# A change to a kernel

A Trainium2 kernel in raw Bass. Each change is traced through the code before it is run; then its result is given, and at the end why.

## The inputs

The reference program's inputs, by name, type and shape:

~~~text
L0_attn_x: float32 [8, 1024, 512]
L0_attn_Wq: float32 [512, 512]
L0_attn_bq: float32 [512]
L0_attn_Wk: float32 [512, 512]
L0_attn_bk: float32 [512]
L0_attn_Wv: float32 [512, 512]
L0_attn_bv: float32 [512]
L0_attn_q_conv: float32 [512, 4]
L0_attn_k_conv: float32 [512, 4]
L0_attn_v_conv: float32 [512, 4]
L0_attn_Wa: float32 [512, 16]
L0_attn_ba: float32 [16]
L0_attn_Wb: float32 [512, 16]
L0_attn_bb: float32 [16]
L0_attn_Wg: float32 [512, 512]
L0_attn_bg: float32 [512]
L0_attn_gn_scale: float32 [512]
L0_attn_gn_bias: float32 [512]
L0_attn_Wo: float32 [512, 512]
L0_attn_bo: float32 [512]
L0_ffn_W_r: float32 [512, 512]
L0_ffn_W_k: float32 [512, 512]
L0_ffn_W_v: float32 [512, 512]
L0_ffn_mu_r: float32 [512]
L0_ffn_mu_k: float32 [512]
~~~

## The kernel

This version passes the check below. Parts that the changes do not touch are left out, as marked.

~~~python
from contextlib import ExitStack
import concourse.bass as bass
from concourse import mybir
F32 = mybir.dt.float32
F32R = mybir.dt.float32r
ALU = mybir.AluOpType
ACT = mybir.ActivationFunctionType
P = 128
C = 512
KT = C // P
B, S = 8, 1024
TOK = 512
NT = B * S // TOK
TPB = S // TOK
H, HD = 16, 32
HG = P // HD
# ... lines 17 to 19 left out
TAPS = 4
LN_EPS = 1e-5
NQ, NK_, NV, NA, NB = range(5)
def split_weight(nc, dve, staged, hi, lo, done):
    nc.vector.tensor_copy(hi, staged).then_inc(done[0], 1)
    done[1] += 1
    dve.wait_ge(done[0], done[1])
    nc.vector.tensor_tensor(lo, staged, hi.bitcast(F32), ALU.subtract).then_inc(done[0], 1)
    done[1] += 1
def product(nc, out, w_hi, w_lo, m, x_hi, x_lo, width=P, tiles=range(KT)):
    terms = [(w, x) for w, x in ((w_hi, x_hi), (w_hi, x_lo), (w_lo, x_hi))]
    last = None
    for k in tiles:
        for n, (w, x) in enumerate(terms):
            last = nc.tensor.matmul(out, w[:, k, m * width:(m + 1) * width], x[:, k, :],
                                    start=(k == 0 and n == 0), stop=(k == KT - 1 and n == 2))
    return last
# ... lines 37 to 41 left out
def ffn_phase(nc, tag, src, dst, w_dram, mu_dram):
    with ExitStack() as ctx:
        def sb(name, shape, dt=F32):
            return ctx.enter_context(nc.sbuf_tensor(f"{tag}_{name}", shape, dt))
        def sem(name):
            return nc.alloc_semaphore(f"{tag}_{name}")
# ... lines 48 to 58 left out
        gate = sb("gate", [P, KT, TOK])
# ... lines 60 to 64 left out
        half = sb("half", [P, 2, TOK])
# ... lines 66 to 71 left out
        ps_mean = ctx.enter_context(nc.psum_tensor(f"{tag}_mean", [P, TOK], F32))
        ps_rstd = ctx.enter_context(nc.psum_tensor(f"{tag}_rstd", [P, TOK], F32))
        ring = [ctx.enter_context(nc.psum_tensor(f"{tag}_ring{n}", [P, TOK], F32)) for n in range(6)]
        w_loaded, w_split, consts = sem("w_loaded"), sem("w_split"), sem("consts")
        x_loaded, xres_loaded, stored = sem("x_loaded"), sem("xres_loaded"), sem("stored")
# ... lines 77 to 82 left out
        gated, relued, act_sq, act_high, act_low = sem("gated"), sem("relued"), sem("act_sq"), sem("act_high"), sem("act_low")
# ... lines 84 to 87 left out
        def _(sp):
# ... lines 89 to 92 left out
            def load_x(t):
                sp.wait_ge(centred, t)
                sp.dma_start(x[:], src[t, :, :, :]).then_inc(x_loaded, 16)
            def slot(t, ahead):
                sp.wait_ge(out_ready, t)
                sp.dma_start(xres[:], src[t, :, :, :]).then_inc(xres_loaded, 16)
                if ahead:
                    load_x(t + 2)
                sp.wait_ge(out_ready, t + 1)
                sp.dma_start(dst[t, :, :, :], out[:]).then_inc(stored, 16)
# ... lines 103 to 109 left out
        def _(dve):
# ... lines 111 to 119 left out
            count = [w_split, 0]
# ... lines 121 to 133 left out
            def mixes(t, n, nth):
                for k in range(KT):
                    last = nc.vector.scalar_tensor_tensor(
# ... lines 137 to 165 left out
            def slot(t, ahead):
                if ahead:
                    centre(t + 1)
                mix_rest(t, "k", 1)
                if ahead:
                    deviations(t + 1)
                    normalise(t + 1)
                act_rest(t, 0)
                if ahead:
                    differ(t + 1)
                act_rest(t, 1)
                if ahead:
                    mixes(t + 1, "r", 0)
                act_rest(t, 2)
                act_rest(t, 3)
                if ahead:
                    mix_rest(t + 1, "r", 0)
                if ahead == 2:
                    sums(t + 2)
                if ahead:
                    mixes(t + 1, "k", 1)
                for m in range(KT):
                    dve.wait_ge(v_done, KT * t + m + 1)
                    dve.wait_ge(gated, KT * t + m + 1)
                    nc.vector.scalar_tensor_tensor(out=gate[:, m, :], in0=ring[(8 + m) % 6][:], scalar=0.5,
                                                   in1=gate[:, m, :], op0=ALU.mult, op1=ALU.mult).then_inc(v_used, 1)
# ... lines 192 to 206 left out
        def _(pool):
# ... lines 208 to 212 left out
            def slot(t, more):
                if more:
                    squares(t + 1)
                pool.wait_ge(xres_loaded, 16 * t + 16)
                pool.wait_ge(stored, 16 * t)
                for m in range(KT):
                    pool.wait_ge(v_used, KT * t + m + 1)
                    last = nc.gpsimd.tensor_tensor(out[:, m, :], gate[:, m, :], xres[:, m, :], ALU.add)
                last.then_inc(out_ready, 1)
# ... lines 222 to 227 left out
        def _(act):
# ... lines 229 to 234 left out
            def high(t, n, nth):
# ... lines 236 to 252 left out
            def slot(t, more):
                if more:
                    square(t + 1)
                for m in range(3):
                    gates(t, m)
                gates(t, 3)
                if more:
                    deviation(t + 1)
                activated(t, 0)
                activated(t, 1)
                activated(t, 2)
                activated(t, 3)
                if more:
                    high(t + 1, "r", 0)
                if more:
                    high(t + 1, "k", 1)
# ... lines 269 to 277 left out
        def _(pe):
# ... lines 279 to 281 left out
            def var(t):
                pe.wait_ge(summed2, t + 1)
                for j in range(KT):
                    last = nc.tensor.matmul(ps_mean[:, j:j + 1], sum2[:, j * P:(j + 1) * P], mean_w[:, 0:1], start=(j == 0),
# ... lines 286 to 291 left out
            def project(t, n, nth, m, done):
                if m == 0:
                    pe.wait_ge(mix_low, 2 * t + nth + 1)
                if nth == 0:
                    if m == 0:
                        pe.wait_ge(relued, KT * t)
                    if m == 2:
                        pe.wait_ge(v_used, KT * t)
                elif m == 2:
                    pe.wait_ge(gated, KT * t + 2)
                product(nc, ring[(4 * nth + m) % 6][:], *W[n], m, mix_h[n], mix_l[n]).then_inc(done, 1)
            def slot(t, more):
                if more:
                    mean(t + 1)
                for m in range(KT):
                    project(t, "r", 0, m, r_done)
                project(t, "k", 1, 0, k_done)
                if more:
                    var(t + 1)
                project(t, "k", 1, 1, k_done)
                if more:
                    spread_rstd(t + 1)
                for m in range(2, KT):
                    project(t, "k", 1, m, k_done)
                pe.wait_ge(gated, KT * t + KT)
                pe.wait_ge(relued, KT * t + 2)
                for k in range(2):
                    pe.wait_ge(act_low, KT * t + k + 1)
                    for m in range(KT):
                        product(nc, ring[(8 + m) % 6][:], *W["v"], m, act_h, act_l, tiles=(k,))
                pe.wait_ge(act_low, KT * t + KT)
                for m in range(KT):
                    product(nc, ring[(8 + m) % 6][:], *W["v"], m, act_h, act_l, tiles=(2, 3)).then_inc(v_done, 1)
# ... lines 325 to 332 left out
def attn_in_phase(nc, tag, src, streams, gate_dram, w_dram, wab_dram, bias_dram, ab_bias_dram, conv_dram):
    with ExitStack() as ctx:
        def sb(name, shape, dt=F32):
            return ctx.enter_context(nc.sbuf_tensor(f"{tag}_{name}", shape, dt))
        def pb(name):
            return ctx.enter_context(nc.psum_tensor(f"{tag}_ps_{name}", [P, TOK], F32))
        def sem(name):
            return nc.alloc_semaphore(f"{tag}_{name}")
        W = {n: (sb(f"w{n}h", [P, KT, C], F32R), sb(f"w{n}l", [P, KT, C], F32R)) for n in "qkvg"}
        wab_h, wab_l = sb("wab_h", [P, KT, P], F32R), sb("wab_l", [P, KT, P], F32R)
        bias = sb("bias", [P, 4, KT])
# ... lines 344 to 354 left out
        half, half2 = sb("half", [P, 2, TOK]), sb("half2", [P, 2, TOK])
# ... lines 356 to 367 left out
        gate = sb("gate", [P, KT, TOK])
# ... lines 369 to 371 left out
        ring = [pb(f"ring{n}") for n in range(4)]
        w_loaded, w_split, padded_w = sem("w_loaded"), sem("w_split"), sem("padded_w")
        consts_pool, sel_step, ready = sem("consts_pool"), sem("sel_step"), sem("ready")
        x_loaded, stored, gate_stored = sem("x_loaded"), sem("stored"), sem("gate_stored")
# ... lines 376 to 383 left out
        q_squared, heads_summed, rooted = sem("q_squared"), sem("heads_summed"), sem("rooted")
        rows_step = sem("rows_step")
        ring_act, ring_dve, gate_ready = sem("ring_act"), sem("ring_dve"), sem("gate_ready")
        D_STEPS, D_UNITS, P_STEPS, P_UNITS = TAPS + 1, 8, 2 * TAPS, 4
# ... lines 388 to 396 left out
        def _(sp):
# ... lines 398 to 405 left out
            def load_x(t):
                sp.wait_ge(centred, t)
                sp.dma_start(x[:], src[t, :, :, :]).then_inc(x_loaded, 16)
            def slot(t, ahead):
                if ahead:
                    load_x(t + 2)
                sp.wait_ge(gate_ready, KT * t + KT)
                sp.dma_start(gate_dram[t, :, :, :], gate[:]).then_inc(gate_stored, 16)
                sp.wait_ge(ring_act, 8 * t + 8)
                sp.wait_ge(ring_dve, 8 * t + 8)
                sp.dma_start(streams[bass.ds(t * CPT, CPT), :, :].rearrange("c p f -> p c f"),
                             buf[:].rearrange("p c s g i -> p c (s g i)")).then_inc(stored, 16)
# ... lines 418 to 425 left out
        def _(dve):
# ... lines 427 to 439 left out
            count = [w_split, 1]
# ... lines 441 to 455 left out
            def deviations(t):
# ... lines 457 to 461 left out
                nc.vector.tensor_tensor(rstd_diag[:], ident[:].unsqueeze(1).to_broadcast([P, KT, P]),
                                        rstd_tok[:].unsqueeze(2).to_broadcast([P, KT, P]), ALU.mult).then_inc(diagonal, 1)
            def normalise(t):
                dve.wait_ge(spread_done, t + 1)
                nc.vector.tensor_tensor(xc[:], xc[:], ps_rstd[:].unsqueeze(1).to_broadcast([P, KT, TOK]),
                                        ALU.mult).then_inc(norm_step, 1)
            def low(t):
                dve.wait_ge(x_high, t + 1)
                nc.vector.tensor_tensor(xl[:], xc[:], xh[:].bitcast(F32), ALU.subtract).then_inc(x_low, 1)
            def mask_tails(t):
                dve.wait_ge(conv_step, D_STEPS * D_UNITS * t)
                dve.wait_ge(pool_conv, P_STEPS * P_UNITS * t)
                nc.vector.tensor_tensor(tail[:].unsqueeze(1), tail[:].unsqueeze(1), start_mask[:, bass.ds(t, 1), :, :],
                                        ALU.mult).then_inc(tails_masked, 1)
                dve.wait_ge(tails_masked, t + 1)
            def convolve(t, u):
                pad, out = padded[u % 3], conv[u % 3]
                at = D_STEPS * (D_UNITS * t + dve_unit(u))
                dve.wait_ge(biased, 12 * t + u + 1)
                nc.vector.tensor_copy(pad[:, 0:TAPS - 1], tail[:, u, :]).then_inc(conv_step, 1)
                dve.wait_ge(conv_step, at + 1)
                nc.vector.tensor_copy(tail[:, u, :], pad[:, TOK:TOK + TAPS - 1]).then_inc(conv_step, 1)
                for n in range(TAPS - 1):
                    dve.wait_ge(conv_step, at + 2 + n)
                    nc.vector.scalar_tensor_tensor(out=out[:], in0=pad[:, n:n + TOK], scalar=taps[:, u // KT, u % KT, n:n + 1],
                                                   in1=out[:], op0=ALU.mult, op1=ALU.add).then_inc(conv_step, 1)
            def norms(t):
                dve.wait_ge(rooted, t + 1)
# ... lines 490 to 496 left out
                nc.vector.tensor_tensor(rows_l[0:4 * H, :], rows[0:4 * H, :], rows_h[0:4 * H, :].bitcast(F32),
                                        ALU.subtract).then_inc(rows_step, 1)
            def slot(t, ahead):
                mask_tails(t)
                if ahead:
                    centre(t + 1)
                for u in range(12):
                    if u % 3 < 2:
                        convolve(t, u)
                if ahead:
                    deviations(t + 1)
                norms(t)
                if ahead:
                    normalise(t + 1)
                for n in range(2 * KT):
                    if ahead and n == 2:
                        low(t + 1)
                    dve.wait_ge(group_done, 32 * t + 16 + 2 * n + 2)
                    j, g = divmod(n, KT)
                    view = buf[:, :, j, g, :]
                    nc.vector.tensor_tensor(view, view, ring[(2 * n + 1) % 4][:].rearrange("p (c i) -> p c i", i=CH),
                                            ALU.mult).then_inc(ring_dve, 1)
                if ahead == 2:
                    sums(t + 2)
# ... lines 521 to 525 left out
            low(0)
            sums(1)
            with dve.Fori(0, NT - 2) as t:
                slot(t, 2)
            slot(NT - 2, 1)
            slot(NT - 1, 0)
        @block.gpsimd
        def _(pool):
# ... lines 534 to 543 left out
            for n in range(4 * KT):
                nc.gpsimd.memset(spread_f[:], 0.0).then_inc(sel_step, 1)
                pool.wait_ge(sel_step, 3 * n + 4)
                view = spread_f[:].rearrange("p (h d) -> p h d", h=HG)
                nc.gpsimd.affine_select(out=view, in_=view, compare_op=ALU.not_equal, fill=1.0, base=-HG * n,
                                        pattern=[[-1, HG], [0, HD]], channel_multiplier=1).then_inc(sel_step, 1)
                pool.wait_ge(sel_step, 3 * n + 5)
                last = nc.gpsimd.tensor_copy(spread[:, n, :], spread_f[:])
                last.then_inc(sel_step, 1)
                pool.wait_ge(sel_step, 3 * n + 6)
            nc.gpsimd.memset(half2[:, 0, 0:1], 0.0).then_inc(consts_pool, 1)
            def squares(t):
                pool.wait_ge(squared, t + 1)
                nc.gpsimd.tensor_tensor(half2[:], gate[:, 0:2, :], gate[:, 2:4, :], ALU.add).then_inc(halved2, 1)
                pool.wait_ge(halved2, t + 1)
                nc.gpsimd.tensor_tensor(sum2[:], half2[:, 0, :], half2[:, 1, :], ALU.add).then_inc(summed2, 1)
            def convolve(t, u):
                at = P_STEPS * (P_UNITS * t + u // 3)
                pad, out = padded[2], conv[2]
                def turn():
                    pool.sem_inc(pool_turns, 1)
# ... lines 565 to 567 left out
                pool.wait_ge(pool_conv, at + 1)
                turn()
                nc.gpsimd.tensor_copy(tail[:, u, :], pad[:, TOK:TOK + TAPS - 1]).then_inc(pool_conv, 1)
                for n in range(TAPS - 1):
                    pool.wait_ge(pool_conv, at + 2 + 2 * n)
                    turn()
                    nc.gpsimd.tensor_scalar(term[:], pad[:, n:n + TOK], taps[:, u // KT, u % KT, n:n + 1], 1.0,
                                            ALU.mult, ALU.mult).then_inc(pool_conv, 1)
                    pool.wait_ge(pool_conv, at + 3 + 2 * n)
                    nc.gpsimd.tensor_tensor(out[:], out[:], term[:], ALU.add).then_inc(pool_conv, 1)
            def slot(t, more):
                pool.wait_ge(tails_masked, t + 1)
                convolve(t, 2)
                if more:
                    squares(t + 1)
                for u in (5, 8, 11):
                    convolve(t, u)
            squares(0)
            with pool.Fori(0, NT - 1) as t:
                slot(t, True)
            slot(NT - 1, False)
        @block.scalar
        def _(act):
            def square(t):
                act.wait_ge(centred, t + 1)
                nc.scalar.activation(gate[:], xc[:], ACT.Square).then_inc(squared, 1)
# ... lines 594 to 596 left out
            def high(t):
                act.wait_ge(norm_step, t + 1)
                nc.scalar.activation(xh[:], xc[:], ACT.Copy).then_inc(x_high, 1)
            def shift(t, u):
# ... lines 601 to 603 left out
                nc.scalar.activation(padded[u % 3][:, TAPS - 1:], ring[u % 4][:], ACT.Identity,
                                     bias=bias[:, u // KT, u % KT:u % KT + 1])
# ... lines 606 to 609 left out
                nc.scalar.activation(conv[u % 3][:], ring[u % 4][:], ACT.Identity, bias=bias_tap[:, u:u + 1],
                                     scale=taps[:, u // KT, u % KT, TAPS - 1:TAPS]).then_inc(biased, 1)
            def silu(t, u):
                j, m = divmod(u, KT)
                wait_convolved(act, t, u)
                if u == 0:
                    act.wait_ge(stored, 16 * t)
                view = buf[:, :, j, m, :]
                nc.scalar.activation(view, conv[u % 3][:].rearrange("p (c i) -> p c i", i=CH), ACT.Silu).then_inc(silued, 1)
                if j < 2:
# ... lines 620 to 624 left out
                    nc.scalar.activation(sq[:, u % 4, :].rearrange("p (c i) -> p c i", i=CH), view,
                                         ACT.Square).then_inc(q_squared, 1)
            def rows_copy(t, n):
                act.wait_ge(group_done, 32 * t + 16 + 2 * n + 1)
                nc.scalar.activation(buf[:, :, NA + n // KT, n % KT, :],
                                     ring[2 * n % 4][:].rearrange("p (c i) -> p c i", i=CH), ACT.Copy).then_inc(ring_act, 1)
            def slot(t, more):
                act.wait_ge(ab_done, t + 1)
                act.wait_ge(rows_step, 4 * t)
                nc.scalar.activation(rows[0:2 * H, :], ps_rows[0:2 * H, :], ACT.Sigmoid,
                                     bias=ab_bias[0:2 * H, :]).then_inc(sigmoided, 1)
                if more:
                    act.wait_ge(gate_stored, 16 * t)
                    square(t + 1)
                for u in range(12):
                    shift(t, u)
                    if u > 1:
                        silu(t, u - 2)
                if more:
                    deviation(t + 1)
                act.wait_ge(heads_summed, 8 * t + 8)
                nc.scalar.activation(rows[2 * H:4 * H, :], ps_rows[2 * H:4 * H, :], ACT.Sqrt).then_inc(rooted, 1)
                if more:
                    act.wait_ge(halved2, t + 2)
                act.wait_ge(gate_stored, 16 * t)
                silu(t, 10)
                for m in range(KT):
                    if m == 2:
                        silu(t, 11)
                    act.wait_ge(group_done, 32 * t + 12 + m + 1)
                    nc.scalar.activation(gate[:, m, :], ring[m][:], ACT.Silu, bias=bias[:, 3, m:m + 1]).then_inc(gate_ready, 1)
                rows_copy(t, 0)
                if more:
                    high(t + 1)
                for n in range(1, 2 * KT):
                    rows_copy(t, n)
            act.wait_ge(ready, 1)
# ... lines 662 to 664 left out
            high(0)
            with act.Fori(0, NT - 1) as t:
                slot(t, True)
            slot(NT - 1, False)
        @block.tensor
        def _(pe):
# ... lines 671 to 673 left out
            def var(t):
                pe.wait_ge(summed2, t + 1)
                for j in range(KT):
                    last = nc.tensor.matmul(ps_mean[:, j:j + 1], sum2[:, j * P:(j + 1) * P], mean_w[:, 0:1], start=(j == 0),
                                            stop=True, skip_group_check=True)
                last.then_inc(var_done, 1)
# ... lines 680 to 689 left out
            def slot(t, more):
                if more:
                    mean(t + 1)
                pe.wait_ge(x_low, t + 1)
                pe.wait_ge(rooted, t)
                product(nc, ps_rows[:], wab_h, wab_l, 0, xh, xl).then_inc(ab_done, 1)
                for u in range(16):
                    j, m = divmod(u, KT)
                    if u < 4:
                        if u == 0:
                            pe.wait_ge(ring_dve, 8 * t)
                            pe.wait_ge(ring_act, 8 * t)
                    else:
                        pe.wait_ge(biased, 12 * t + u - 3)
                    product(nc, ring[u % 4][:], *W["qkvg"[j]], m, xh, xl).then_inc(group_done, 1)
                    if 4 <= u < 12:
                        head_sums(t, u - 4)
                    if more and u == 11:
                        var(t + 1)
                    if more and u == 14:
                        spread_rstd(t + 1)
                for n in range(16):
                    if n < 4:
                        pe.wait_ge(gate_ready, 4 * t + n + 1)
                    else:
                        pe.wait_ge((ring_act, ring_dve)[n % 2], 8 * t + n // 2 - 1)
                    if n == 0:
                        pe.wait_ge(rows_step, 4 * t + 4)
                    which = spread[:, n // 2 + n % 2 * 2 * KT, :]
                    nc.tensor.matmul(ring[n % 4][:], which, rows_h[:], start=True, stop=False)
                    nc.tensor.matmul(ring[n % 4][:], which, rows_l[:], start=False, stop=True).then_inc(group_done, 1)
            pe.wait_ge(ready, 1)
# ... lines 722 to 724 left out
            var(0)
            spread_rstd(0)
            with pe.Fori(0, NT - 1) as t:
                slot(t, True)
            slot(NT - 1, False)
DELTA, NOT_FIRST, FIRST, IN_BLOCK, OFF_BLOCK = range(5)
BLOCK = 4
PAIRS = B // 2
# ... lines 733 to 739 left out
def recurrence_phase(nc, tag, streams, masks_dram, o_all):
    with ExitStack() as ctx:
        def sb(name, shape, dt=F32):
            return ctx.enter_context(nc.sbuf_tensor(f"{tag}_{name}", shape, dt))
        def pb(name, width):
            t = ctx.enter_context(nc.psum_tensor(f"{tag}_ps_{name}", [P, G * width * CH], F32))
            return t[:].rearrange("p (g w i) -> p g w i", g=G, i=CH)
        def sem(name):
            return nc.alloc_semaphore(f"{tag}_{name}")
# ... lines 749 to 766 left out
        state = sb("state", [P, B, KT, CH])
# ... lines 768 to 795 left out
        def chunk_rows(p, c):
            return streams.rearrange("(b c) p f -> b c p f", c=NCH)[2 * p:2 * p + 2, bass.ds(c, 1), :, :].rearrange("b c p f -> p (b c) f")
        block = ctx.enter_context(nc.Block())
        @block.sync
        def _(sp):
# ... lines 801 to 813 left out
            with sp.Fori(0, NCH) as c:
# ... lines 815 to 824 left out
        def _(pool):
            mul = ALU.mult
            def scale(m, s, loads):
# ... lines 828 to 850 left out
            def first_inverse(m):
# ... lines 852 to 854 left out
                nc.gpsimd.tensor_tensor(tg[:, 0], masks[:, DELTA, :].rearrange("p (g i) -> p g i", i=CH), a_pair[:, 0],
                                        ALU.subtract).then_inc(t2_ready, 1)
# ... lines 857 to 871 left out
            for m in range(3):
                scale(m, m, 1)
# ... lines 874 to 878 left out
            with pool.Fori(0, NCH) as c:
                for p in range(PAIRS):
                    n = c * PAIRS + p
                    scale(n + 3, (p + 3) % PAIRS, c + (p + 3) // PAIRS + 1)
# ... lines 883 to 887 left out
        def _(dve):
            tr = nc.vector.transpose
            def scans(m, s):
# ... lines 891 to 895 left out
                nc.vector.tensor_tensor_scan(dmat[:].rearrange(flat), decays[:, 0, :], masks[:, DELTA, :], 0.0,
                                             ALU.mult, ALU.add).then_inc(dmat_ready, 1)
# ... lines 898 to 900 left out
                nc.vector.tensor_tensor_scan(gam[s][:].rearrange(flat), decays[:, 0, :], decays[:, 1, :], 0.0,
                                             ALU.mult, ALU.add).then_inc(gam_ready, 1)
                dve.wait_ge(kb_ready, m + 1)
                tr(kb_t[:], kb[:]).then_inc(kbt_ready, 1)
            def triangles(m, s):
# ... lines 906 to 911 left out
                nc.vector.tensor_tensor(a_pair[:], ps_scores[:, :, 1, :].unsqueeze(1).to_broadcast(pair), d_pair[:],
                                        ALU.mult).then_inc(apair_ready, 1)
# ... lines 914 to 916 left out
                nc.vector.tensor_tensor(kwp_next[s][:, 1], ps_scores[:, :, 0, :], dmat[:], ALU.mult).then_inc(pt_ready, 1)
            def inverse(n):
# ... lines 919 to 921 left out
                nc.vector.tensor_tensor(inv_t[:], y2[:], ps_end[:, :, 0, :], ALU.add).then_inc(inv_ready, 1)
            def residual(n, p, loads):
# ... lines 924 to 926 left out
                nc.vector.tensor_tensor(z_t[:].rearrange("p (b g) i -> p b g i", b=2), inb[p][:, :, NV],
                                        ps_chain[:, :, 2, :].rearrange("p (b g) i -> p b g i", b=2),
                                        ALU.subtract).then_inc(zt_ready, 1)
# ... lines 930 to 932 left out
            def after_a(m):
# ... lines 934 to 938 left out
                nc.vector.tensor_tensor(tg[:, 1], a_pair[:, 1], ps_a[:, :, 1, :], ALU.subtract).then_inc(g_ready, 1)
            def after_f(m):
# ... lines 941 to 944 left out
                nc.vector.tensor_tensor(yf[:, 0], tf[:, 0], ps_f[:, :, 0, :], ALU.subtract).then_inc(y1_ready, 1)
                tr(f2_t[:], ps_f[:, :, 1, :]).then_inc(f2t_ready, 1)
            def after_tg(m):
# ... lines 948 to 953 left out
                nc.vector.tensor_tensor(tf[:], tg[:], both(ps_tg), ALU.add).then_inc(tf_ready, 1)
                dve.wait_ge(tf_ready, m + 1)
                tr(f_t[:], tf[:, 1]).then_inc(ft_ready, 1)
            def after_f2(m):
# ... lines 958 to 964 left out
                nc.vector.tensor_tensor(y2[:], yf[:, 0], ps_f2[:, :, 0, :], ALU.add).then_inc(y2_ready, 1)
# ... lines 966 to 970 left out
            def new_state(n, p):
                dve.wait_ge(o_ready, n + 1)
                dve.wait_ge(sdec_ready, n + 1)
                nc.vector.tensor_tensor(state_of(p), s_decayed[:], ps_chain[:, :, 0, :], ALU.add).then_inc(state_ready, 1)
# ... lines 975 to 989 left out
            with dve.Fori(0, NCH) as c:
# ... lines 991 to 1003 left out
        def _(act):
            def f_square(m):
# ... lines 1006 to 1008 left out
                nc.scalar.activation(yf[:, 1], ps_f[:, :, 1, :], ACT.Copy).then_inc(f2_ready, 1)
            def update(n):
                act.wait_ge(solved, n + 1)
                act.wait_ge(wrote, n)
                nc.scalar.activation(u[:], ps_end[:, :, 1, :], ACT.Copy).then_inc(u_ready, 1)
            def output(n, p, c):
                act.wait_ge(wrote, n + 1)
                nc.scalar.activation(o_all[:, 2 * p:2 * p + 2, :, bass.ds(c * CH, CH)],
                                     ps_chain[:, :, 1, :].rearrange("p (b g) i -> p b g i", b=2), ACT.Copy).then_inc(o_ready, 1)
            def write_terms(m, s):
# ... lines 1019 to 1022 left out
                nc.scalar.activation(kwp[:], kwp_next[s][:], ACT.Copy).then_inc(kwp_ready, 1)
            write_terms(0, 0)
            f_square(0)
            with act.Fori(0, NCH) as c:
# ... lines 1027 to 1033 left out
        def _(pe):
            def per_head(out, lhs_t, rhs, done, firsts=(0,)):
                pe.sem_inc(pe_turns, 1)
                for g in range(G):
                    for h in range(HG):
                        rows = slice(h * HD, (h + 1) * HD)
                        last = nc.tensor.matmul(out(rows, g), lhs_t(rows, g), rhs(rows, g), start=g in firsts,
                                                stop=True, skip_group_check=True)
                last.then_inc(done, 1)
# ... lines 1043 to 1081 left out
                per_head(lambda r, g: ps_chain[r, g, 1:3, :], lambda r, g: state_t[r, g, :], lambda r, g: gqk[r, :, g, :],
                         read_done, firsts=(0, KT))
            def solve(n):
                pe.wait_ge(z_ready, n + 1)
                pe.wait_ge(inv_ready, n + 1)
                per_head(lambda r, g: ps_end[r, g, 1, :], lambda r, g: inv_t[r, g, :], lambda r, g: z[r, g, :], solved)
            def into_state(n):
                pe.wait_ge(u_ready, n + 1)
                pe.wait_ge(kwp_ready, n + 1)
                per_head(lambda r, g: ps_chain[r, g, 0:2, :], lambda r, g: u[r, g, :], lambda r, g: kwp[r, :, g, :], wrote,
                         firsts=())
            scores(0)
            a_square(0)
            blocks(0)
            scores(1)
            a_square(1)
            f_square(0)
            blocks(1)
            f_fourth(0)
            with pe.Fori(0, NCH * PAIRS) as n:
                scores(n + 2)
                inverse(n)
                from_state(n)
                a_square(n + 2)
                f_square(n + 1)
                solve(n)
                blocks(n + 2)
                f_fourth(n + 1)
                into_state(n)
def attn_out_phase(nc, tag, o_all, gate_dram, src, dst, wo_dram, vec_dram):
    with ExitStack() as ctx:
        def sb(name, shape, dt=F32):
# ... lines 1114 to 1240 stand in the diff
            nc.gpsimd.memset(head_mean[:], 1.0 / HD).then_inc(pool_step, 1)
            pool.wait_ge(pool_step, 1)
            nc.gpsimd.affine_select(out=view, in_=view, compare_op=ALU.is_ge, fill=0.0, base=0,
                                    pattern=[[-HD, HG], [0, HD]], channel_multiplier=1).then_inc(pool_step, 1)
# ... lines 1245 to 1298 stand in the diff
    gate = nc.dram_tensor("gate", [NT, P, KT, TOK], F32).ap()
    streams = nc.dram_tensor("streams", [B * NCH, P, 5 * KT * CH], F32).ap()
    with nc.cleanup_on_exit():
        ffn_phase(nc, "ffn1", x, x1, ffn_w, ffn_mu)
    with nc.cleanup_on_exit():
        attn_in_phase(nc, "ain", x1, streams, gate, attn_w, wab, attn_bias, ab_bias, taps)
    with nc.sbuf_tensor("o_all", [P, B, KT, S], F32) as o_all:
        with nc.cleanup_on_exit():
            recurrence_phase(nc, "rec", streams, masks, o_all)
        with nc.cleanup_on_exit():
            attn_out_phase(nc, "aout", o_all, gate, x1, x2, wo, out_vec)
    with nc.cleanup_on_exit():
        ffn_phase(nc, "ffn2", x2, out, ffn_w, ffn_mu)
def kernel(**inputs):
    import numpy as np
    import concourse.bacc as bacc
    from concourse.bass_utils import run_bass_kernel_spmd
    a = {name: np.asarray(value) for name, value in inputs.items()}
    attn = {name[len("L0_attn_"):]: value for name, value in a.items() if name.startswith("L0_attn_")}
    ffn = {name[len("L0_ffn_"):]: value for name, value in a.items() if name.startswith("L0_ffn_")}
    def tiles(x):
        return np.ascontiguousarray(x.reshape(NT, TOK, KT, P).transpose(0, 3, 2, 1))
    def weight(w):
        return np.ascontiguousarray(w.reshape(KT, P, -1).transpose(1, 0, 2))
    def vectors(vs):
        return np.ascontiguousarray(np.stack(vs).reshape(len(vs), KT, P).transpose(2, 0, 1))
    arrays = {
        "in_x": tiles(attn["x"].reshape(B * S, C)),
        "in_masks": recurrence_masks(),
        **{f"in_ffn_{n}": weight(ffn[f"W_{n}"].T) for n in "rkv"},
        "in_mu": vectors([ffn["mu_r"], ffn["mu_k"]]),
        **{f"in_w{n}": weight(attn[f"W{n}"]) for n in "qkvg"},
# ... lines 1331 to 1340 left out
    out = nc.dram_tensor("out", [NT, P, KT, TOK], F32, kind="ExternalOutput").ap()
# ... lines 1342 to 1346 left out
    return np.ascontiguousarray(got.transpose(0, 3, 2, 1)).reshape(B, S, C)
~~~

## The check

Each version is built for the chip and then run in the instruction-level simulator with its race detector on. The run must end, and the outputs must be finite and agree with the reference within bounds. A version can fail by a data race, a semaphore race, a deadlock, NaN or inf, wrong values, a read of memory that it has not written, or a refusal by the build. The simulator fills memory that was never written with NaN and refuses most reads of bytes that still belong to an earlier tile.

## Change 1, to the kernel above

~~~diff
--- before.py
+++ after.py
@@ -1114,127 +1114,143 @@
             return ctx.enter_context(nc.sbuf_tensor(f"{tag}_{name}", shape, dt))
         def sem(name):
             return nc.alloc_semaphore(f"{tag}_{name}")
+        RING = 7
+        XS = 6
         w_hi, w_lo = sb("w_hi", [P, KT, C], F32R), sb("w_lo", [P, KT, C], F32R)
-        gated = [sb(f"gated{s}", [P, KT, TOK]) for s in range(2)]
+        gate = [sb(f"gate{s}", [P, KT, TOK]) for s in range(2)]
         high = [sb(f"high{s}", [P, KT, TOK], F32R) for s in range(2)]
         low = [sb(f"low{s}", [P, KT, TOK], F32R) for s in range(2)]
-        x = sb("x", [P, KT, TOK])
+        x = sb("x", [P, XS, TOK])
         vec = sb("vec", [P, 3, KT])
         head_mean = sb("head_mean", [P, P])
         parts = sb("parts", [P, KT, TPB, 6])
         moments = sb("moments", [P, KT, 2])
         head = sb("head", [P, KT, 2])
-        m2, var, std, rstd = (sb(n, [P, KT]) for n in ("m2", "var", "std", "rstd"))
-        scale, shift, mu_scale = (sb(n, [P, KT]) for n in ("scale", "shift", "mu_scale"))
+        m2, var, std, rstd, mu_scale = (sb(n, [P, KT]) for n in ("m2", "var", "std", "rstd", "mu_scale"))
+        scale, shift = sb("scale", [P, B, KT]), sb("shift", [P, B, KT])
         ps_head = ctx.enter_context(nc.psum_tensor(f"{tag}_ps_head", [P, TOK], F32))
-        ring = [ctx.enter_context(nc.psum_tensor(f"{tag}_ring{n}", [P, TOK], F32)) for n in range(KT)]
-        aggregated = sem("aggregated")
+        ring = [ctx.enter_context(nc.psum_tensor(f"{tag}_ring{n}", [P, TOK], F32)) for n in range(RING)]
         w_loaded, w_split, ready, pool_step = sem("w_loaded"), sem("w_split"), sem("ready"), sem("pool_step")
         gate_loaded = [sem("gate_loaded0"), sem("gate_loaded1")]
-        x_loaded, stored = sem("x_loaded"), sem("stored")
-        stat_step, head_summed, rooted, scaled = sem("stat_step"), sem("head_summed"), sem("rooted"), sem("scaled")
-        normed, gate_used, high_ready, low_ready = sem("normed"), sem("gate_used"), sem("high_ready"), sem("low_ready")
+        x_loaded, stored = [sem(f"x_loaded{s}") for s in range(XS)], [sem(f"stored{s}") for s in range(XS)]
+        stat_step, partial_done, head_summed, rooted, scaled = (
+            sem("stat_step"), sem("partial_done"), sem("head_summed"), sem("rooted"), sem("scaled"))
+        normed, gated, high_ready, low_ready = sem("normed"), sem("gated"), sem("high_ready"), sem("low_ready")
         projected, added = sem("projected"), sem("added")
+        def o_tile(t):
+            return o_all[:, t // TPB, :, t % TPB * TOK:(t % TPB + 1) * TOK]
         block = ctx.enter_context(nc.Block())
         @block.sync
         def _(sp):
-            def load_gate(t, s):
-                sp.dma_start(gated[s][:], gate_dram[t, :, :, :]).then_inc(gate_loaded[s], 16)
-            sp.dma_start(x[:], wo_dram).then_inc(w_loaded, 16)
+            def load_gate(t):
+                sp.dma_start(gate[t % 2][:], gate_dram[t, :, :, :]).then_inc(gate_loaded[t % 2], 16)
+            def load_x(n):
+                sp.dma_start(x[:, n % XS, :], src[n // KT, :, n % KT, :]).then_inc(x_loaded[n % XS], 16)
             sp.dma_start(vec[:], vec_dram).then_inc(w_loaded, 16)
-            for s in range(2):
-                load_gate(s, s)
+            load_gate(0)
+            sp.dma_start(x[:, 0:KT, :], wo_dram).then_inc(w_loaded, 16)
+            load_gate(1)
+            for n in range(KT, XS):
+                load_x(n)
             sp.wait_ge(w_split, 2)
-            sp.dma_start(x[:], src[0, :, :, :]).then_inc(x_loaded, 16)
-            def slot(t, s, next_gate, next_x):
-                if next_gate:
-                    sp.wait_ge(low_ready, t + 1)
-                    load_gate(t + 2, s)
-                sp.wait_ge(added, KT * t + KT)
-                sp.dma_start(dst[t, :, :, :], x[:]).then_inc(stored, 16)
-                if next_x:
-                    sp.wait_ge(stored, 16 * t + 16)
-                    sp.dma_start(x[:], src[t + 1, :, :, :]).then_inc(x_loaded, 16)
-            with sp.Fori(0, B - 1) as b:
-                for s in range(TPB):
-                    slot(b * TPB + s, s, True, True)
-            for s in range(TPB):
-                slot(NT - TPB + s, s, False, s + 1 < TPB)
-            sp.wait_ge(stored, 16 * NT)
+            for n in range(KT):
+                load_x(n)
+            for n in range(KT * NT):
+                if n % KT == 0 and n // KT + 2 < NT:
+                    sp.wait_ge(gated, n + KT)
+                    load_gate(n // KT + 2)
+                sp.wait_ge(added, n + 1)
+                sp.dma_start(dst[n // KT, :, n % KT, :], x[:, n % XS, :]).then_inc(stored[n % XS], 16)
+                if 0 < n and n - 1 + XS < KT * NT:
+                    sp.wait_ge(stored[(n - 1) % XS], 16 * ((n - 1) // XS + 1))
+                    load_x(n - 1 + XS)
+            for s in range(XS):
+                sp.wait_ge(stored[s], 16 * len(range(s, KT * NT, XS)))
         @block.vector
         def _(dve):
-            STEPS = 12
-            count = [w_split, 0]
-            dve.wait_ge(w_loaded, 32)
-            split_weight(nc, dve, x[:], w_hi[:], w_lo[:], count)
-            dve.wait_ge(w_split, count[1])
-            nc.vector.memset(parts[:], 0.0).then_inc(ready, 1)
-            dve.wait_ge(ready, 1)
-            def statistics(b):
-                at = STEPS * b
-                def step(n):
-                    dve.wait_ge(stat_step, at + n)
-                for g in range(KT):
-                    for half in range(TPB):
-                        last = nc.vector.bn_stats(parts[:, g, half, :],
-                                                  o_all[:, bass.ds(b, 1), g, half * TOK:(half + 1) * TOK].rearrange("p a t -> p (a t)"))
-                last.then_inc(stat_step, 1)
-                step(1)
-                dve.sem_inc(aggregated, 1)
+            STEPS = 11
+            def partial(b, g):
+                for half in range(TPB):
+                    last = nc.vector.bn_stats(parts[:, g, half, :], o_all[:, b, g, half * TOK:(half + 1) * TOK])
+                last.then_inc(stat_step if g == KT - 1 else partial_done, 1)
+            def aggregate(b):
+                dve.wait_ge(partial_done, (KT - 1) * (b + 1))
+                dve.wait_ge(stat_step, STEPS * b + 1)
+                dve.wait_ge(head_summed, b)
                 for g in range(KT):
                     last = nc.vector.bn_aggr(moments[:, g, :], parts[:, g, :, :].rearrange("p a s -> p (a s)"))
                 last.then_inc(stat_step, 1)
-                step(2)
+                dve.wait_ge(stat_step, STEPS * b + 2)
                 nc.vector.tensor_tensor(m2[:], moments[:, :, 0], moments[:, :, 0], ALU.mult).then_inc(stat_step, 1)
-                step(3)
+                dve.wait_ge(stat_step, STEPS * b + 3)
                 nc.vector.tensor_tensor(moments[:, :, 1], moments[:, :, 1], m2[:], ALU.add).then_inc(stat_step, 1)
+            def head_variance(b):
                 dve.wait_ge(head_summed, b + 1)
                 nc.vector.tensor_copy(head[:].rearrange("p g s -> p (g s)"), ps_head[:, 0:2 * KT]).then_inc(stat_step, 1)
-                step(5)
+                dve.wait_ge(stat_step, STEPS * b + 5)
                 nc.vector.tensor_tensor(m2[:], head[:, :, 0], head[:, :, 0], ALU.mult).then_inc(stat_step, 1)
-                step(6)
+                dve.wait_ge(stat_step, STEPS * b + 6)
                 nc.vector.tensor_tensor(var[:], head[:, :, 1], m2[:], ALU.subtract).then_inc(stat_step, 1)
-                step(7)
+                dve.wait_ge(stat_step, STEPS * b + 7)
                 nc.vector.tensor_scalar_add(var[:], var[:], 1e-5).then_inc(stat_step, 1)
+            def head_scale(b):
                 dve.wait_ge(rooted, b + 1)
                 nc.vector.reciprocal(rstd[:], std[:]).then_inc(stat_step, 1)
-                step(9)
-                dve.wait_ge(normed, TPB * b)
-                nc.vector.tensor_tensor(scale[:], rstd[:], vec[:, 0, :], ALU.mult).then_inc(stat_step, 1)
-                step(10)
-                nc.vector.tensor_tensor(mu_scale[:], head[:, :, 0], scale[:], ALU.mult).then_inc(stat_step, 1)
-                step(11)
-                nc.vector.tensor_tensor(shift[:], vec[:, 1, :], mu_scale[:], ALU.subtract).then_inc(stat_step, 1)
-                step(12)
-                nc.vector.tensor_copy(mu_scale[:], scale[:]).then_inc(scaled, 1)
-                dve.wait_ge(scaled, b + 1)
-            def prepare(t, b, s):
-                dve.wait_ge(normed, t + 1)
-                dve.wait_ge(gate_loaded[s], 16 * b + 16)
-                nc.vector.tensor_tensor(gated[s][:], gated[s][:],
-                                        o_all[:, bass.ds(b, 1), :, s * TOK:(s + 1) * TOK].rearrange("p a g t -> p (a g) t"),
-                                        ALU.mult).then_inc(gate_used, 1)
-                dve.wait_ge(high_ready, t + 1)
-                nc.vector.tensor_tensor(low[s][:], gated[s][:], high[s][:].bitcast(F32), ALU.subtract).then_inc(low_ready, 1)
-            def finish(t):
-                dve.wait_ge(x_loaded, 16 * t + 16)
+                dve.wait_ge(stat_step, STEPS * b + 9)
+                nc.vector.tensor_tensor(scale[:, b, :], rstd[:], vec[:, 0, :], ALU.mult).then_inc(stat_step, 1)
+                dve.wait_ge(stat_step, STEPS * b + 10)
+                nc.vector.tensor_tensor(mu_scale[:], head[:, :, 0], scale[:, b, :], ALU.mult).then_inc(stat_step, 1)
+                dve.wait_ge(stat_step, STEPS * b + 11)
+                nc.vector.tensor_tensor(shift[:, b, :], vec[:, 1, :], mu_scale[:], ALU.subtract).then_inc(scaled, 1)
+            def gate_first(g):
+                dve.wait_ge(normed, g + 1)
+                dve.wait_ge(gate_loaded[0], 16)
+                view = o_tile(0)[:, g, :]
+                nc.vector.tensor_tensor(view, gate[0][:, g, :], view, ALU.mult).then_inc(gated, 1)
+            def split_low(t, g):
+                dve.wait_ge(high_ready, KT * t + g + 1)
+                if t > 1:
+                    dve.wait_ge(projected, KT * (t - 1))
+                nc.vector.tensor_tensor(low[t % 2][:, g, :], o_tile(t)[:, g, :], high[t % 2][:, g, :].bitcast(F32),
+                                        ALU.subtract).then_inc(low_ready, 1)
+            def finish(t, m):
+                n = KT * t + m
+                dve.wait_ge(x_loaded[n % XS], 16 * (n // XS + 1))
+                dve.wait_ge(projected, n + 1)
+                nc.vector.scalar_tensor_tensor(out=x[:, n % XS, :], in0=ring[n % RING][:], scalar=vec[:, 2, m:m + 1],
+                                               in1=x[:, n % XS, :], op0=ALU.add, op1=ALU.add).then_inc(added, 1)
+            for g in range(KT):
+                partial(0, g)
+            aggregate(0)
+            dve.wait_ge(w_loaded, 32)
+            head_variance(0)
+            nc.vector.tensor_copy(w_hi[:], x[:, 0:KT, :]).then_inc(w_split, 1)
+            head_scale(0)
+            dve.wait_ge(w_split, 1)
+            nc.vector.tensor_tensor(w_lo[:], x[:, 0:KT, :], w_hi[:].bitcast(F32), ALU.subtract).then_inc(w_split, 1)
+            for g in range(KT):
+                gate_first(g)
+            for g in range(KT):
+                split_low(0, g)
+            for g in range(KT):
+                partial(1, g)
+            aggregate(1)
+            head_variance(1)
+            head_scale(1)
+            for t in range(NT):
+                b, s = divmod(t, TPB)
                 for m in range(KT):
-                    dve.wait_ge(projected, KT * t + m + 1)
-                    nc.vector.scalar_tensor_tensor(out=x[:, m, :], in0=ring[m][:], scalar=vec[:, 2, m:m + 1], in1=x[:, m, :],
-                                                   op0=ALU.add, op1=ALU.add).then_inc(added, 1)
-            def sequence(b, more):
-                prepare(b * TPB + 1, b, 1)
-                if more:
-                    statistics(b + 1)
-                finish(b * TPB)
-                if more:
-                    prepare(b * TPB + 2, b + 1, 0)
-                finish(b * TPB + 1)
-            statistics(0)
-            prepare(0, 0, 0)
-            with dve.Fori(0, B - 1) as b:
-                sequence(b, True)
-            sequence(B - 1, False)
+                    if t + 1 < NT:
+                        split_low(t + 1, m)
+                    if b + 2 < B and s == 0:
+                        partial(b + 2, m)
+                        if m == KT - 1:
+                            aggregate(b + 2)
+                    if b + 2 < B and s == 1 and m == 2:
+                        head_variance(b + 2)
+                    if b + 2 < B and s == 1 and m == 3:
+                        head_scale(b + 2)
+                    finish(t, m)
         @block.gpsimd
         def _(pool):
             view = head_mean[:].rearrange("p (h d) -> p h d", h=HG)
@@ -1245,54 +1261,68 @@
             pool.wait_ge(pool_step, 2)
             nc.gpsimd.affine_select(out=view, in_=view, compare_op=ALU.is_ge, fill=0.0, base=HD - 1,
                                     pattern=[[HD, HG], [0, HD]], channel_multiplier=-1).then_inc(pool_step, 1)
+            for t in range(1, NT):
+                pool.wait_ge(gate_loaded[t % 2], 16 * (t // 2 + 1))
+                for g in range(KT):
+                    pool.wait_ge(normed, KT * t + g + 1)
+                    if t == 1 and g == 0:
+                        pool.wait_ge(gated, KT)
+                    o_view = o_tile(t)[:, g, :]
+                    nc.gpsimd.tensor_tensor(o_view, gate[t % 2][:, g, :], o_view, ALU.mult).then_inc(gated, 1)
         @block.scalar
         def _(act):
             def root(b):
-                act.wait_ge(stat_step, 12 * b + 8)
+                act.wait_ge(stat_step, 11 * b + 8)
                 nc.scalar.activation(std[:], var[:], ACT.Sqrt).then_inc(rooted, 1)
-            def norm(t, b, s):
+            def norm(t, g):
+                b = t // TPB
                 act.wait_ge(scaled, b + 1)
+                view = o_tile(t)[:, g, :]
+                nc.scalar.activation(view, view, ACT.Identity, bias=shift[:, b, g:g + 1], scale=scale[:, b, g:g + 1]).then_inc(normed, 1)
+            def split(t, g):
+                act.wait_ge(gated, KT * t + g + 1)
+                if t > 1:
+                    act.wait_ge(projected, KT * (t - 1))
+                nc.scalar.activation(high[t % 2][:, g, :], o_tile(t)[:, g, :], ACT.Copy).then_inc(high_ready, 1)
+            root(0)
+            for g in range(KT):
+                norm(0, g)
+            for g in range(KT):
+                norm(1, g)
+                split(0, g)
+            root(1)
+            for t in range(NT):
+                b, s = divmod(t, TPB)
                 for g in range(KT):
-                    view = o_all[:, bass.ds(b, 1), g, s * TOK:(s + 1) * TOK].rearrange("p a t -> p (a t)")
-                    last = nc.scalar.activation(view, view, ACT.Identity, bias=shift[:, g:g + 1], scale=scale[:, g:g + 1])
-                last.then_inc(normed, 1)
-                act.wait_ge(gate_used, t + 1)
-                nc.scalar.activation(high[s][:], gated[s][:], ACT.Copy).then_inc(high_ready, 1)
-            def sequence(b, more):
-                act.wait_ge(projected, KT * TPB * b)
-                norm(b * TPB + 1, b, 1)
-                if more:
-                    root(b + 1)
-                    act.wait_ge(projected, KT * TPB * b + KT)
-                    norm(b * TPB + 2, b + 1, 0)
-            act.wait_ge(ready, 1)
-            root(0)
-            norm(0, 0, 0)
-            with act.Fori(0, B - 1) as b:
-                sequence(b, True)
-            sequence(B - 1, False)
+                    if t + 2 < NT:
+                        norm(t + 2, g)
+                    if t + 1 < NT:
+                        split(t + 1, g)
+                if s == 1 and b + 2 < B:
+                    root(b + 2)
         @block.tensor
         def _(pe):
             def head_stats(b):
-                pe.wait_ge(stat_step, 12 * b + 4)
+                pe.wait_ge(stat_step, 11 * b + 4)
                 nc.tensor.matmul(ps_head[:, 0:2 * KT], head_mean[:], moments[:].rearrange("p g s -> p (g s)"),
                                  start=True, stop=True).then_inc(head_summed, 1)
-            def project(t, s):
-                pe.wait_ge(low_ready, t + 1)
-                pe.wait_ge(added, KT * t)
+            def project(t, m):
+                n = KT * t + m
+                if n >= RING:
+                    pe.wait_ge(added, n - RING + 1)
+                product(nc, ring[n % RING][:], w_hi, w_lo, m, high[t % 2], low[t % 2]).then_inc(projected, 1)
+            pe.wait_ge(pool_step, 3)
+            head_stats(0)
+            pe.wait_ge(w_split, 2)
+            for t in range(NT):
+                b, s = divmod(t, TPB)
+                if t == 1:
+                    head_stats(1)
+                pe.wait_ge(low_ready, KT * t + KT)
                 for m in range(KT):
-                    product(nc, ring[m][:], w_hi, w_lo, m, high[s], low[s]).then_inc(projected, 1)
-            def sequence(b, more):
-                project(b * TPB, 0)
-                if more:
-                    head_stats(b + 1)
-                project(b * TPB + 1, 1)
-            pe.wait_ge(pool_step, 3)
-            pe.wait_ge(ready, 1)
-            head_stats(0)
-            with pe.Fori(0, B - 1) as b:
-                sequence(b, True)
-            sequence(B - 1, False)
+                    project(t, m)
+                    if s == 1 and m == 0 and b + 2 < B:
+                        head_stats(b + 2)
 def macaron_block(nc, x, masks, ffn_w, ffn_mu, attn_w, wab, attn_bias, ab_bias, taps, wo, out_vec, out):
     x1 = nc.dram_tensor("x1", [NT, P, KT, TOK], F32).ap()
     x2 = nc.dram_tensor("x2", [NT, P, KT, TOK], F32).ap()
~~~

### Trace

1. Hunks in order.
- Allocations: `RING = 7`, `XS = 6`; `gated` tiles become `gate`; `x` has 6 slots; `scale`/`shift` become `[P, B, KT]`; the ring has 7 banks beside `ps_head`; `x_loaded` and `stored` become lists; `partial_done` and the semaphore `gated` are new; `aggregated` goes.
- SP: `x` moves per 512-column slice, unrolled over n = 0..63.
- DVE: memset of `parts` and `ready` go; statistics split into `partial`, `aggregate`, `head_variance`, `head_scale`; `gate_first`, `split_low`, `finish` per slice.
- Pool: gates tiles 1..15 in place in `o_all`.
- ACT: `norm` and `split` per slice, `root` moved.
- PE: `project` per slice, `head_stats` moved.

2. Space. `o_all` is 8·4·1024·4 = 131072 bytes per partition. `w_hi`, `w_lo` 16384; `gate`, `high`, `low` 16384 each; `x` 6·2048 = 12288. Sum 208896. Small: `vec` 48, `head_mean` 512, `parts` 192, `moments` and `head` 64, five `[P, KT]` 80, `scale`+`shift` 256: 1152. Total 210048. The Trainium skill's SBUF page gives about 208 KiB usable, so about 2,800 bytes remain; rounding small tensors to 32 bytes adds little. PSUM: 7 + 1 = 8 banks of 2 KiB, exactly full. Both fit.

3. Is `parts` read unwritten without the memset? `partial` writes `parts[:, g, half, :]`, the 6-element bn_stats output, for both halves of every g before `bn_aggr`. `aggregate` waits `partial_done >= 3*(b+1)` and `stat_step >= 11*b+1`. Closed. The removed `ready` waits take no remaining producer with them.

4. `stat_step` count: g = 3 of partial 1, bn_aggr 2, m2 3, add 4, copy 5, m2 6, subtract 7, eps 8, reciprocal 9, scale 10, mu_scale 11; the shift increments `scaled`. Eleven per batch agrees with `11 * b + 4` (PE) and `11 * b + 8` (ACT). Only DVE increments it, and batch b+2's partial follows head_scale(b+1) in program order. No foreign increment meets a wait.

5. Statistics reuse. `moments` is overwritten by aggregate(b) after `head_summed >= b`. `ps_head` is rewritten by head_stats(b+1) after `stat_step >= 11(b+1)+4`, past the copy. `std` is rewritten after 11b+8, past reciprocal(b-1). `mu_scale`: the old wait on `scaled` is gone; is shift(b-1)'s read ordered before mu_scale(b)'s write? mu_scale(b) waits `stat_step >= 11b+10`, raised by DVE operations issued after that shift; the Trainium skill's PSUM page states that the VectorE queue is strict FIFO, and its VectorE page that a next op starts only after the pipe empties unless not held. The write also follows many waits, including `rooted`, which depends on later DVE results. Closed.

6. Startup. DVE: partial(0), aggregate(0), `w_loaded >= 32` (two DMAs of 16, the full total), head_variance(0). PE gives head_summed 1 after `pool_step` 3 and stat_step 4. `w_hi` copies x slots 0..3; `w_lo` waits `w_split` 1. SP prefetches n = 4, 5 into slots 4, 5, disjoint from the weight, and loads n = 0..3 after `w_split` 2. ACT root(0) meets 8, norm(0) meets scaled 1, gate_first(g) meets normed g+1, split(0,g) meets gated g+1, split_low(0,g) follows.

7. Can DVE block in head_variance(1), which needs head_summed 2, while PE reaches head_stats(1) only at t = 1? PE at t = 0 needs low_ready 4, already given, and n = 0..3 is below 7, so no `added` wait. Then head_stats(1) needs stat_step 15, given by aggregate(1). ACT root(1) comes after norm(1) and split(0), which need scaled 1 and gated 4. It needs stat_step 19. No cycle.

8. t = 0 of the loop: ACT norm(2,g) needs scaled 2, given before the DVE loop. split(1,g) needs gated 5+g, from Pool after gate_loaded[1] 16, normed 5+g and gated 4. split_low(1,0) then runs, partial(2,m) reads raw batch 2, and aggregate(2) needs head_summed 2, given. finish(0,m) needs projected m+1.

9. Middle, b = 1, t = 3. head_variance(3) at m = 2 needs head_summed 4: PE head_stats(3) follows project(3,0), n = 12, `added >= 6`, met. head_scale(3) at m = 3 needs rooted 4: ACT root(3) ends its t = 3 iteration after norm(5,g), needing scaled 3, and split(4,g), needing gated 17+g and projected 12. Scaled 3 came at t = 1. Tile 4's gate is loaded at SP n = 8 after gated 12 and added 8. None needs head_scale(3). ACT t = 4 then does norm(6), scaled 4, given at t = 3. Last: t = 14, 15 skip statistics; norm stops at tile 15, split_low at tile 15. No deadlock.

10. `gated` has two incrementers. DVE raises it to 4; Pool's first increment follows `pool.wait_ge(gated, KT)`. Each value has one possible source. normed, high_ready and low_ready each have one engine, in tile-slice order.

11. `o_all` in place: partial(b) reads raw data; norm writes after `scaled >= b+1`, which follows the aggregate. Pool waits normed 4t+g+1; ACT split waits gated; split_low waits high_ready, raised by ACT after that gated wait, so Pool's write is ordered before DVE's read. Scale and shift have their own slot per batch, so later batches overwrite nothing.

12. `high`/`low` reuse: `projected >= KT*(t-1)` means tile t-2 fully projected; PE had waited low_ready for t-2, so split_low(t-2)'s read of `high` is finished too. PE waits low_ready 4t+4, which covers high through DVE. `gate[t%2]`: load_gate(t+2) waits gated 4t+4. Closed.

13. Ring: n = 7 waits added 1, finish(0) having read bank 0; generally n-6. PE and DVE never share a bank unordered. The matmul group opens with start and closes before `projected`.

14. x slots: at n = 1 SP waits stored[0] 16 and loads 6 into slot 0; finish 6 waits x_loaded[0] 32. At n = 58, store 57 is awaited and 63 loaded into slot 3. The stores 58..63 use distinct slots and the final loop awaits 176 for slots 0..3 (11 uses) and 160 for 4, 5. One DMA is in flight per semaphore. Shapes are `[P, 512]` on both sides.

15. Operand legality: Pool's multiply touches only SBUF; finish has one PSUM input and an SBUF scalar; all tiles start at partition 0. Arithmetic matches: gate times normalised o, split high/low, bias `vec[:, 2, m]`, residual x.

16. Weighing: no fault was found. The riskiest new access is Pool's in-place write of `o_all` read by DVE's `split_low`, closed by `act.wait_ge(gated, KT * t + g + 1)` feeding `high_ready`. The SBUF margin is thin, about 2,800 bytes. The forecast is a pass.

Verdict before the run: it passes the check (chance of passing: 87 in 100).

### Result

The version passed the check. It also gave the right result on a Trainium2 chip.

## Why change 1 passed

A near version failed with a data race:

~~~text
RaceCondition: Single-core race (core 0)
READ(aout_moments) without proper synchronization with prior op WRITE(aout_moments) which is DVE instruction #3916, but this READ is only synchronized with DVE instructions through #3915.
Prior Instruction I-4695 : DVE TensorTensor wait:S[aout_stat_step]>=3 out=[dt.float32@aout_moments_set+1:[[8, 128], [2, 4]]] in=[dt.float32@aout_moments_set+1:[[8, 128], [2, 4]], dt.float32@aout_m2_set:[[4, 128], [1, 4]]] op=AluOpType.add  update:S[aout_stat_step]++1
[cut]
~~~

From that version to this one:

~~~diff
--- before.py
+++ after.py
@@ -1134,6 +1134,6 @@
         gate_loaded = [sem("gate_loaded0"), sem("gate_loaded1")]
         x_loaded, stored = [sem(f"x_loaded{s}") for s in range(XS)], [sem(f"stored{s}") for s in range(XS)]
-        stat_step, aggregated, head_summed, rooted, scaled = (
-            sem("stat_step"), sem("aggregated"), sem("head_summed"), sem("rooted"), sem("scaled"))
+        stat_step, partial_done, head_summed, rooted, scaled = (
+            sem("stat_step"), sem("partial_done"), sem("head_summed"), sem("rooted"), sem("scaled"))
         normed, gated, high_ready, low_ready = sem("normed"), sem("gated"), sem("high_ready"), sem("low_ready")
         projected, added = sem("projected"), sem("added")
@@ -1173,7 +1173,7 @@
                 for half in range(TPB):
                     last = nc.vector.bn_stats(parts[:, g, half, :], o_all[:, b, g, half * TOK:(half + 1) * TOK])
-                last.then_inc(stat_step if g == KT - 1 else aggregated, 1)
+                last.then_inc(stat_step if g == KT - 1 else partial_done, 1)
             def aggregate(b):
-                dve.wait_ge(aggregated, KT * b + KT - 1)
+                dve.wait_ge(partial_done, (KT - 1) * (b + 1))
                 dve.wait_ge(stat_step, STEPS * b + 1)
                 dve.wait_ge(head_summed, b)
@@ -1185,5 +1185,4 @@
                 dve.wait_ge(stat_step, STEPS * b + 3)
                 nc.vector.tensor_tensor(moments[:, :, 1], moments[:, :, 1], m2[:], ALU.add).then_inc(stat_step, 1)
-                dve.sem_inc(aggregated, 1)
             def head_variance(b):
                 dve.wait_ge(head_summed, b + 1)
@@ -1305,7 +1304,5 @@
         def _(pe):
             def head_stats(b):
-                pe.wait_ge(aggregated, KT * b + KT)
-                if b > 0:
-                    pe.wait_ge(stat_step, 11 * (b - 1) + 5)
+                pe.wait_ge(stat_step, 11 * b + 4)
                 nc.tensor.matmul(ps_head[:, 0:2 * KT], head_mean[:], moments[:].rearrange("p g s -> p (g s)"),
                                  start=True, stop=True).then_inc(head_summed, 1)
~~~

The easiest place to break was the tensor engine's read of `moments` in `head_stats`. DVE's last write there is the in-place add of `m2`, and that add carries its own `.then_inc(stat_step, 1)`, the fourth of eleven per batch. PE reads after `pe.wait_ge(stat_step, 11 * b + 4)`, so the awaited increment is the write's own. Only DVE increments `stat_step`, so nothing else can meet the wait.

The near version put `dve.sem_inc(aggregated, 1)` after the add, and PE waited on `aggregated` instead. The message says the READ is synchronized only through DVE instruction #3915, while the add, I-4695, is #3916. The add had itself waited for `aout_stat_step` to reach 3, so the sequencer's later increment vouches for the earlier result and not for the add. The reader is cut off; it is likely the `head_stats` matmul for batch 0. The deciding rule is in the Trainium skill's PSUM page and agrees with the message: an increment on an engine instruction fires at completion, while one by the sequencer waits only for dispatch.

The earlier kernel also had `dve.sem_inc(aggregated, 1)`, but there PE waited `12 * b + 4` on `stat_step`. The near version on a chip: not run.

The trace in hindsight. The forecast was right. Step 4 decided it: it counts the add as 4, matches that to PE's `11 * b + 4`, and notes that only DVE increments `stat_step`; step 6 puts the PE read behind it. The recount agrees: 210048 bytes with about 2,800 left, `stat_step` 15 and 19 for batch 1, `added >= 6` at n = 12, and 176 or 160 for the final stores. Step 16 named Pool's write of `o_all` as the riskiest access, whereas the near run broke at `moments`. The pass settles the fit in SBUF, the absence of a deadlock and the unrolled slot counts. No step rested on left-out lines.

To carry over. When a change moves a cross-engine wait to another semaphore, check that the awaited increment is attached to the last writing instruction or to a later compute instruction of the same engine, and is not a sequencer `sem_inc` issued after it with no wait or drain between.
